# A change to a kernel

A Trainium2 kernel in raw Bass. Each change is traced through the code before it is run; then its result is given, and at the end why.

## The inputs

From the reference program:

~~~python
kernel_name = 'mk_audio_tower_d1_tok_audfeat512_r4_549df8'
~~~

The reference program's inputs, by name, type and shape:

~~~text
x: float32 [32, 1024, 48]
L0_tok_chan_w: float32 [64, 8]
L0_tok_chan_b: float32 [64, 8]
L0_tok_conv_w: float32 [128, 512, 8]
L0_tok_marker: float32 [128]
L0_attn_qkv_w: float32 [384, 128]
L0_attn_qkv_b: float32 [384]
L0_attn_out_w: float32 [128, 128]
L0_attn_out_b: float32 [128]
L0_ffn_Wg: float32 [128, 8]
L0_ffn_bg: float32 [8]
L0_ffn_W1: float32 [8, 128, 128]
L0_ffn_b1: float32 [8, 128]
L0_ffn_W2: float32 [8, 128, 128]
L0_ffn_b2: float32 [8, 128]
~~~

## The kernel

This version passes the check below. Parts that the changes do not touch are left out, as marked.

~~~python
from contextlib import ExitStack
import numpy as np
import concourse.bass as bass
from concourse import mybir
ALU = mybir.AluOpType
ACT = mybir.ActivationFunctionType
F32 = mybir.dt.float32
F32R = mybir.dt.float32r
AX = mybir.AxisListType
P = 128
BATCH, T_RAW, CHANS = 32, 1024, 48
PATCH, PER_CHAN, MAX_CHANS = 8, 8, 64
TOKENS = T_RAW // PATCH
HID = 128
HEADS, HD = 8, 16
EXPERTS = 8
KCH = PATCH * CHANS // P
GB = 4
GROUPS = BATCH // GB
GT = GB * TOKENS
TILES = BATCH + 1
MT = BATCH
EPS = 1e-5
SCALE = HD ** -0.5
XSLOTS = 4
# ... lines 26 to 35 stand in the diff
NCOLS = _columns()
def audio_tower_kernel(nc, xt, convw, consts, wqkv, wo, w1, w2, b2bd, out):
    parts_dram = nc.dram_tensor("parts_dram", [GROUPS, 2, HEADS, 2, HD, GT], F32).ap()
    ctx = ExitStack()
    with ctx:
        def sb(name, shape, dt=F32):
            return ctx.enter_context(nc.sbuf_tensor(name, shape, dt))
        def sem(name):
            return ctx.enter_context(nc.semaphore(name))
        cst = sb("cst", [P, NCOLS])
        def const(name):
            at, n = COLS[name]
            return cst[:, at:at + n]
        conv_sb = sb("conv_sb", [P, KCH, PER_CHAN, HID])
        weff = sb("weff", [P, KCH, HID])
        cbw = sb("cbw", [P, KCH, HID])
        ones = sb("ones", [P, P])
        pe_bias = sb("pe_bias", [P, HID])
        x_sb = sb("x_sb", [P, XSLOTS, KCH, GT])
        h = sb("h", [P, TILES, HID])
        stats = sb("stats", [P, TILES, 6])
        ln_tmp = sb("ln_tmp", [P, 6, TILES])
        rstd = sb("rstd", [P, TILES])
        shift = sb("shift", [P, TILES])
# ... lines 60 to 66 stand in the diff
        rope_a = sb("rope_a", [P, 2, GB, TOKENS])
        rope_b = sb("rope_b", [P, 2, GB, TOKENS])
        q32 = sb("q32", [P, 2, GB, TOKENS])
        k_all = sb("k_all", [P, BATCH, TOKENS])
        v_all = sb("v_all", [P, BATCH, HID])
# ... lines 72 to 98 stand in the diff
        w2_sb = conv_flat[:, EXPERTS * HID:2 * EXPERTS * HID].rearrange("p (e n) -> p e n", e=EXPERTS)
# ... lines 100 to 105 stand in the diff
        gate = x_flat[:, at + TE:at + 2 * TE].rearrange("p (n e) -> p n e", n=TILES)
        gt = x_flat[:, at + 2 * TE:at + 6 * TE].rearrange("p (a n e) -> p a n e", a=4, n=TILES)
# ... lines 108 to 114 stand in the diff
        consts_in = sem("consts_in")
        conv_in = sem("conv_in")
        weights_in = sem("weights_in")
# ... lines 118 to 122 left out
        pool_chain = sem("pool_chain")
# ... lines 124 to 132 left out
        rec_done = sem("rec_done")
# ... lines 134 to 136 left out
        h_done = sem("h_done")
# ... lines 138 to 141 left out
        ready = {k: sem(f"{k}_ready") for k in ("xnT", "q", "qp", "k", "kp", "v", "smk", "out")}
        taken = {k: sem(f"{k}_taken") for k in ("xnT", "q", "qp", "k", "kp", "v", "smk", "out")}
        setup_ready = sem("setup_ready")
        setup_taken = sem("setup_taken")
        marker_set = sem("marker_set")
# ... lines 147 to 153 stand in the diff
        k_stacked = [sem(f"k_stacked{s}") for s in range(2)]
        max_scored = sem("max_scored")
        negm_done = sem("negm_done")
        scored = sem("scored")
        exp_done = sem("exp_done")
        pv_done = sem("pv_done")
        norm_done = sem("norm_done")
# ... lines 161 to 187 left out
        block = ctx.enter_context(nc.Block())
# ... lines 189 to 195 left out
        def _(sp):
            sp.dma_start(cst[:, :], consts).then_inc(consts_in, 16)
# ... lines 198 to 200 left out
            sp.dma_start(wqkv_sb[:, :, :], wqkv).then_inc(weights_in, 16)
            sp.dma_start(wo_sb[:, :], wo).then_inc(weights_in, 16)
# ... lines 203 to 210 left out
            def put(which, g):
                for part in range(2):
                    dst = parts_dram[bass.ds(g, 1), which].rearrange("g h a d n -> g a h d n")[0, part]
                    sp.dma_start(dst, split[:, 2 * which + part, :].bitcast(F32)).then_inc(parts_out[which], 16)
            def stack_q(g, s):
                for e in range(2):
                    for j in range(4):
                        row = P // 2 * e + HD * j
                        src = parts_dram[bass.ds(g, 1), 0].rearrange(
                            "g (r e) a d n -> g e a d r n", e=2)[0, e, j // 2]
                        dst = q_stack[s][row:row + HD, e:HEADS:2, :, :].rearrange("p r b t -> p r (b t)")
                        sp.dma_start(dst.bitcast(F32), src).then_inc(q_stacked[s], 16)
            def stack_k(g, s):
                for e in range(2):
                    src = parts_dram[bass.ds(g, 1), 1].rearrange("g (r e) a d n -> g e (a d) r n", e=2)[0, e]
                    for j in range(2):
                        row = P // 2 * e + 2 * HD * j
                        dst = k_stack[s][row:row + 2 * HD, :, :, :].rearrange("p r b t -> p r (b t)")
                        sp.dma_start(dst.bitcast(F32), src).then_inc(k_stacked[s], 16)
            def hold(signal, value):
                sp.wait_ge(signal, value)
                if not isinstance(value, int):
                    sp.sem_inc(sp_held, 1)
# ... lines 234 to 249 left out
            def store(g):
                sp.wait_ge(y_taken, (g + 1) * EXPERTS)
                sp.dma_start(out[bass.ds(g * GB, GB), 1:TOKENS + 1, :].rearrange("b t c -> t b c"),
                             h[:, bass.ds(g * GB, GB), :]).then_inc(stored, 16)
            with sp.Fori(0, GROUPS, 1) as g:
                store(g)
            sp.wait_ge(y_taken, (GROUPS + 1) * EXPERTS)
            sp.dma_start(out[:, 0, :], h[0:BATCH, MT, :]).then_inc(stored, 16)
            sp.wait_ge(stored, 16 * (GROUPS + 1))
        @block.gpsimd
        def _(pool):
            def hold(signal, value):
                pool.wait_ge(signal, value)
                if not isinstance(value, int):
# ... lines 264 to 271 stand in the diff
                    pool.wait_ge(marker_set, 1)
                pool.tensor_tensor(h[:, bass.ds(g * GB, GB), :], h[:, bass.ds(g * GB, GB), :],
                                   obias[:, :].rearrange("p (a n) -> p a n", a=1).to_broadcast([P, GB, HID]),
                                   ALU.add).then_inc(h_biased, 1)
                for which, halves in ((0, ("q", "qp")), (1, ("k", "kp"))):
                    x32 = q32[:, s] if which == 0 else k_all[:, bass.ds(g * GB, GB), :]
# ... lines 278 to 280 left out
                    hold(taken[halves[0]], g + 1)
                    hold(taken[halves[1]], g + 1)
                    if not isinstance(g, int) or g >= 2:
                        if which == 0:
                            hold(scored, (g - 1) * GB)
                    pool.tensor_tensor(x32, rope_a[:, which], rope_b[:, which],
                                       ALU.add).then_inc(rope_summed, 1)
                    hold(rope_summed, 2 * g + which + 1)
                    if not isinstance(g, int) or g >= 1:
                        hold(parts_out[which], g * 32)
                    pool.tensor_copy(hi, x32).then_inc(rope_high, 1)
# ... lines 292 to 304 stand in the diff
                stage_a(g, 0, False)
                stage_a(g + 1, 1, False)
            def keep(g, s):
                hold(x2t_taken, g + 1)
                pool.tensor_copy(x2T[:, bass.ds(g * GT, GT)], xnT[:, s, :]).then_inc(x2_kept, 1)
# ... lines 310 to 313 left out
            pool.tensor_copy(x2T[:, GROUPS * GT:], xnT[:, 0, 0:P]).then_inc(x2_kept, 1)
            pool.wait_ge(gate_done, 1)
            def regroup(g, s):
                if not isinstance(g, int):
                    hold(wT_ready, g - 1)
                pool.tensor_copy(wgrp[:, s, :].rearrange("p (b e) -> p b e", b=GB),
                                 gate[:, bass.ds(g * GB, GB), :]).then_inc(wgrp_done, 1)
# ... lines 321 to 325 left out
        @block.scalar
        def _(act):
            act.wait_ge(consts_in, 16)
            nc.scalar.copy(ident_r[:, :], const("ident")).then_inc(ident_r_done, 1)
            def root(n):
                act.wait_ge(var_done, n)
                nc.scalar.activation(ln_tmp[:, 5, :], ln_tmp[:, 4, :], ACT.Sqrt).then_inc(std_done, 1)
            root(1)
# ... lines 334 to 355 stand in the diff
                    if b == 0 and not last:
# ... lines 357 to 367 stand in the diff
                act.wait_ge(mq_max, half + 1)
                nc.scalar.activation(pmq[:, half, :], bank(6 + half)[:, 0:P + 1], ACT.Exp,
                                     bias=mq[:, half, 1:2], scale=SCALE,
                                     accum_out=mq[:, half, 2:3]).then_inc(mq_exp, 1)
            root(2)
            def take_x2(g, s):
                act.wait_ge(x2t_ready, g + 1)
                if not isinstance(g, int) or g >= 2:
                    act.wait_ge(x2_kept, g - 1)
                    act.wait_ge(logits_ready, g - 1)
                nc.scalar.copy(xnT[:, s, :], bank(s)).then_inc(x2t_taken, 1)
# ... lines 379 to 386 left out
            nc.scalar.copy(xnT[:, 0, 0:P], bank(0)[:, 0:P]).then_inc(x2t_taken, 1)
            act.wait_ge(gap_done, 1)
            nc.scalar.activation(gs[:, 3, :], gs[:, 2, :], ACT.Exp).then_inc(gap_exp, 1)
            def gelu(n, e, cols, late):
# ... lines 391 to 393 left out
                at, _ = COLS["b1"]
                nc.scalar.activation(hid[:, e % 2, 0:cols], bank(e % 2)[:, 0:cols], ACT.Gelu,
                                     bias=cst[:, at + e:at + e + 1]).then_inc(gelu_done, 1)
            def experts(g, first=False):
                for e in range(EXPERTS):
                    gelu(g * EXPERTS + e, e, GT, not first or e >= 2)
                    if e == 1:
# ... lines 401 to 407 stand in the diff
                experts(g)
            for e in range(EXPERTS):
                gelu(GROUPS * EXPERTS + e, e, BATCH, True)
# ... lines 411 to 417 stand in the diff
            v = nc.vector
            links = [0]
            def link(ins):
                links[0] += 1
# ... lines 422 to 439 stand in the diff
                at, _ = COLS[table]
                for d in range(PER_CHAN):
                    for j in range(KCH):
                        c = at + j * PER_CHAN + d
                        w = cst[:, c:c + 1]
                        if d == 0:
                            ins = v.tensor_scalar(acc[:, j, :], conv_sb[:, j, d, :], w, None, ALU.mult)
                        else:
                            ins = v.scalar_tensor_tensor(out=acc[:, j, :], in0=conv_sb[:, j, d, :], scalar=w,
                                                         in1=acc[:, j, :], op0=ALU.mult, op1=ALU.add)
                    if d < PER_CHAN - 1:
                        link(ins)
                ins.then_inc(weff_done, 1)
            dve.wait_ge(bias_sum, 1)
            v.tensor_tensor(pe_bias[:, :], bank(2)[:, 0:HID], const("pe"), ALU.add).then_inc(pe_bias_done, 1)
            dve.wait_ge(pe_bias_done, 1)
            at, _ = COLS["marker"]
# ... lines 457 to 460 left out
            def tok(g, s):
                dve.wait_ge(tok_done, g + 1)
                v.tensor_tensor(grp(h, g), bank(s).rearrange("p (b n) -> p b n", b=GB),
                                pe_bias[:, :].rearrange("p (a n) -> p a n", a=1).to_broadcast([P, GB, HID]),
                                ALU.add).then_inc(h_done, 1)
                dve.wait_ge(h_done, g + 3)
# ... lines 467 to 474 left out
            def layernorm_scales():
# ... lines 476 to 483 left out
                v.tensor_scalar(t[4], t[1], 1.0 / HID, EPS, ALU.mult, ALU.add).then_inc(var_done, 1)
                norms[0] += 1
                dve.wait_ge(std_done, norms[0])
                link(v.reciprocal(rstd[:, :], t[5]))
                link(v.scalar_tensor_tensor(out=shift[:, :], in0=t[0], scalar=-0.5, in1=rstd[:, :],
                                            op0=ALU.mult, op1=ALU.mult))
            dve.wait_ge(stats_done, GROUPS)
            layernorm_scales()
            def normalize(dst, n):
                return v.tensor_scalar(dst, h[:, bass.ds(n, 1), :].rearrange("p a n -> p (a n)"),
                                       rstd[:, bass.ds(n, 1)], shift[:, bass.ds(n, 1)], ALU.mult, ALU.add)
            normalize(xn[:, 1, 0, :], MT).then_inc(setup_xn, 1)
            dve.wait_ge(setup_ready, 1)
            v.tensor_copy(xnT_m[:, :], bank(3)[:, 0:P]).then_inc(setup_taken, 1)
            bias_at, _ = COLS["bias"]
            v.tensor_scalar(bv_wide[:, :], ones[:, :], cst[:, bias_at + 4:bias_at + 5], None,
                            ALU.mult).then_inc(setup_taken, 1)
# ... lines 501 to 514 stand in the diff
            def make_xn(g, s):
                if not isinstance(g, int) or g >= 2:
                    dve.wait_ge(ready["xnT"], g - 1)
# ... lines 518 to 520 left out
            def take(name, g):
                c = ("q", "qp", "k", "kp").index(name)
                bank_of = {"q": 7, "qp": 6, "k": 7, "kp": 6}[name]
                table = const("cos" if c % 2 == 0 else "sin")
                dst = (rope_a if c % 2 == 0 else rope_b)[:, c // 2]
                dve.wait_ge(ready[name], g + 1)
                if not isinstance(g, int) or g >= 1:
                    dve.wait_ge(rope_summed, 2 * g - 1 + c // 2)
                v.scalar_tensor_tensor(out=dst, in0=bank(bank_of).rearrange("p (b t) -> p b t", b=GB),
                                       scalar=cst[:, bias_at + c:bias_at + c + 1],
                                       in1=table.rearrange("p (a t) -> p a t", a=1).to_broadcast([P, GB, TOKENS]),
                                       op0=ALU.add, op1=ALU.mult).then_inc(taken[name], 1)
            def negmax_of(n, b, s, smk_ready, late):
                dve.wait_ge(max_scored, n + 1)
                v.tensor_reduce(negmax[:, b % 2, :], bank(0, 2).rearrange("p (h t) -> p h t", h=HEADS),
                                AX.X, ALU.max, negate=True).then_inc(row_max, 1)
                dve.wait_ge(row_max, n + 1)
                if smk_ready is not None:
# ... lines 539 to 554 stand in the diff
                v.tensor_tensor(grp(h, g), bank(6).rearrange("p (b n) -> p b n", b=GB), grp(h, g),
                                ALU.add).then_inc(taken["out"], 1)
                dve.wait_ge(taken["out"], g + 2)
                for b in range(GB):
                    ins = v.bn_stats(stats[:, bass.ds(g * GB + b, 1), :].rearrange("p a n -> p (a n)"),
                                     h[:, bass.ds(g * GB + b, 1), :].rearrange("p a n -> p (a n)"))
# ... lines 561 to 565 left out
            negmax_of(0, 0, 0, 1, False)
            def dve_step(g, s):
                static = isinstance(g, int)
# ... lines 569 to 574 stand in the diff
                    norm(n - 1, GB - 1, 1 - s)
                if not last:
# ... lines 577 to 591 stand in the diff
                make_xn(g + 2, s)
            with_xn(0, 0)
            with dve.Fori(1, GROUPS - 4, 2) as g:
# ... lines 595 to 599 left out
            norm(BATCH - 1, 3, 1)
            take_out(GROUPS - 1)
            for half in range(2):
                dve.wait_ge(mq_step, half + 1)
                link(v.tensor_reduce(mq[:, half, 0:1], bank(6 + half)[:, 0:P + 1], AX.X, ALU.max))
                v.tensor_scalar(mq[:, half, 1:2], mq[:, half, 0:1], -SCALE, None,
                                ALU.mult).then_inc(mq_max, 1)
            for half in range(2):
                dve.wait_ge(mq_exp, half + 1)
                link(v.reciprocal(mq[:, half, 3:4], mq[:, half, 2:3]))
                v.tensor_scalar(pmq[:, half, :], pmq[:, half, :], mq[:, half, 3:4], None,
                                ALU.mult).then_inc(mq_norm, 1)
# ... lines 612 to 616 left out
            link(v.tensor_tensor(mq_sel[:, :, :],
                                 bank(6)[:, 0:BATCH * HEADS].rearrange("p (b h) -> p b h", b=BATCH),
                                 const("headmask").rearrange("p (a h) -> p a h", a=1)
                                 .to_broadcast([P, BATCH, HEADS]), ALU.mult))
            v.tensor_reduce(attT_m[:, :], mq_sel[:, :, :], AX.X, ALU.add).then_inc(mq_att, 1)
            dve.wait_ge(mq_step, 5)
            link(v.tensor_tensor(h[0:BATCH, MT, :], bank(7)[0:BATCH, 0:HID], h[0:BATCH, MT, :], ALU.add))
            link(v.bn_stats(stats[:, MT, :], h[:, MT, :]))
            dve.wait_ge(stats_done, 2 * GROUPS)
            layernorm_scales()
            def x2(g, s):
                if not isinstance(g, int) or g >= 2:
                    dve.wait_ge(x2t_ready, g - 1)
                for b in range(GB):
                    ins = normalize(xn[:, s, b, :], g * GB + b)
                ins.then_inc(x2n_done, 1)
            def take_logits(g, s, n=GB):
# ... lines 634 to 640 stand in the diff
            x2(1, 1)
            take_logits(0, 0)
            with dve.Fori(1, GROUPS - 2, 2) as g:
# ... lines 644 to 648 left out
            normalize(xn[:, 0, 0, :], MT).then_inc(x2n_done, 1)
# ... lines 650 to 652 left out
            def wide(t):
                return t.rearrange("p (n a) -> p n a", a=1).to_broadcast([P, TILES, EXPERTS])
            rank = const("rank").rearrange("p (a e) -> p a e", a=1).to_broadcast([P, TILES, EXPERTS])
# ... lines 656 to 665 left out
            v.tensor_tensor(gs[:, 2, :], gs[:, 1, :], gs[:, 0, :], ALU.subtract).then_inc(gap_done, 1)
# ... lines 667 to 674 left out
            def add_y(m, e, g, tiles, rows):
                dve.wait_ge(y_ready, m + 1)
                for b in range(tiles):
                    t = h[0:rows, bass.ds(g * GB + b, 1), :].rearrange("p a n -> p (a n)")
                    w = gate[0:rows, bass.ds(g * GB + b, 1), e]
                    ins = v.scalar_tensor_tensor(out=t, in0=bank(2 + e % 2)[0:rows, b * P:b * P + P],
# ... lines 681 to 696 left out
        def _(pe):
            mm = nc.tensor.matmul
# ... lines 699 to 705 left out
            def tok(g, slot, landed):
                pe.wait_ge(x_in[slot], landed)
                pe.wait_ge(h_done, g + 1)
                for b in range(GB):
                    for j in range(KCH):
                        ins = mm(bank(slot % 2)[:, b * P:(b + 1) * P], x_sb[:, slot, j, b * P:(b + 1) * P],
# ... lines 712 to 716 left out
            ident = const("ident")
            pe.wait_ge(setup_xn, 1)
            nc.tensor.transpose(bank(3)[:, 0:P], xn[:, 1, 0, :], ident).then_inc(setup_ready, 1)
            pe.wait_ge(setup_taken, 2)
# ... lines 721 to 727 stand in the diff
                if not isinstance(g, int) or g >= 1:
                    pe.wait_ge(taken["kp"], g)
                    pe.wait_ge(taken["out"], g - 1 if not isinstance(g, int) or g >= 2 else 1)
                for b in range(GB):
                    ins = nc.tensor.transpose(bank(6)[:, b * P:(b + 1) * P], xn[:, s, b, :], ident)
                ins.then_inc(ready["xnT"], 1)
            AFTER = {"q": "smk", "qp": "xnT", "k": "q", "kp": "qp", "v": "k", "smk": "v"}
            def project(name, g, s):
                if name != "q":
                    pe.wait_ge(taken[AFTER[name]], g + 1)
                else:
                    pe.wait_ge(taken["xnT"], g + 1)
                    if not isinstance(g, int) or g >= 1:
                        pe.wait_ge(taken["smk"], g)
                c = ("q", "qp", "k", "kp").index(name)
                mm(bank(7 if c % 2 == 0 else 6), wqkv_sb[:, c, :], xnT[:, s, :], start=True,
                   stop=True).then_inc(ready[name], 1)
            def project_v(g, s):
                pe.wait_ge(taken["k"], g + 1)
                for b in range(GB):
                    ins = mm(bank(7)[:, b * P:(b + 1) * P], xnT[:, s, b * P:(b + 1) * P], wqkv_sb[:, 4, :],
                             start=True, stop=True)
                ins.then_inc(ready["v"], 1)
            def marker_scores(g, s):
# ... lines 752 to 758 stand in the diff
                pe.wait_ge(norm_done, (g + 1) * GB)
# ... lines 760 to 766 stand in the diff
                    pe.wait_ge(q_stacked[s], landed[0])
                    pe.wait_ge(k_stacked[s], landed[1])
                if not (isinstance(n, int) and n == 0):
                    pe.wait_ge(negm_done, n)
                for hd in range(HEADS):
                    ins = mm(bank(hd // 4)[:, hd % 4 * P:(hd % 4 + 1) * P], q_stack[s][:, hd, b, :],
                             k_stack[s][:, hd // 2, b, :], start=True, stop=True)
                ins.then_inc(max_scored, 1)
            def score(n, b, s, late):
                pe.wait_ge(negm_done, n + 1)
                if not (isinstance(n, int) and n == 0):
                    pe.wait_ge(exp_done, n)
                if late:
                    pe.wait_ge(norm_done, n - 1)
                nm = negm[b % 2]
                for r in range(HEADS // 2):
                    at = r % 2 * 2 * P
                    mm(bank(2 + r // 2)[:, at:at + 2 * P], k_stack[s][:, r, b, :],
                       q_stack[s][:, 2 * r:2 * r + 2, b, :], start=True, stop=False)
                    for e in range(2):
                        mm(bank(2 + r // 2)[:, at + e * P:at + (e + 1) * P],
                           nm[:, 2 * r + e:2 * r + e + 1].to_broadcast([P, P]), ident_r[:, :],
                           start=False, stop=(e == 1))
# ... lines 790 to 810 stand in the diff
                    return 16 * NQ * (g // 2 + 1), 16 * NK * (g // 2 + 1)
                return (g - s) * (8 * NQ) + 16 * NQ, (g - s) * (8 * NK) + 16 * NK
            pe.wait_ge(ident_r_done, 1)
# ... lines 814 to 820 left out
            def step(g, s):
                static = isinstance(g, int)
# ... lines 823 to 826 left out
                score(n, 0, s, not first)
                score_max(n + 1, 1, s, None)
# ... lines 829 to 835 stand in the diff
                score(n + 1, 1, s, not first)
# ... lines 837 to 858 stand in the diff
            for half in range(2):
                for b in range(16):
                    mm(bank(6 + half)[:, 0:P], qm_shift[:, 120 - HEADS * b:248 - HEADS * b],
                       k_all[:, 16 * half + b, :], start=(b == 0), stop=(b == 15))
                mm(bank(6 + half)[:, P:P + 1], qm_tiled[:, :, :].rearrange("p a h -> p (a h)"), qm[:, 1:2],
                   start=True, stop=True).then_inc(mq_step, 1)
            pe.wait_ge(norm_done, BATCH)
            for half in range(2):
                pe.wait_ge(mq_norm, half + 1)
                nc.tensor.transpose(bank(4)[:, half * P:(half + 1) * P], pmq[:, half, 0:P], ident)
                ins = mm(bank(5)[0:1, half * P:(half + 1) * P], pmq[:, half, P:P + 1], ident,
# ... lines 870 to 875 stand in the diff
                ins = mm(bank(6)[:, b * HEADS:(b + 1) * HEADS], v_all[:, b, :],
                         pmqT[:, :, :].rearrange("p a n -> p (a n)")[:, b * HEADS:(b + 1) * HEADS],
                         start=False, stop=(b == BATCH - 1), skip_group_check=True)
            ins.then_inc(mq_step, 1)
            pe.wait_ge(mq_att, 1)
            mm(bank(7)[0:BATCH, 0:HID], attT_m[:, :], wo_sb[:, :], start=True, stop=True).then_inc(mq_step, 1)
            def x2(g, s):
                pe.wait_ge(x2n_done, g + 1)
                if not isinstance(g, int) or g >= 2:
                    pe.wait_ge(x2t_taken, g - 1)
# ... lines 886 to 898 stand in the diff
            gate_logits(0, 0)
            with pe.Fori(1, GROUPS - 2, 2) as g:
# ... lines 901 to 906 left out
            nc.tensor.transpose(bank(0)[:, 0:P], xn[:, 0, 0, :], ident).then_inc(x2t_ready, 1)
# ... lines 908 to 917 left out
            def expert_out(n, e, tiles, rows, late):
# ... lines 919 to 921 left out
                for b in range(tiles):
                    ins = mm(bank(2 + e % 2)[0:rows, b * P:(b + 1) * P], hid[:, e % 2, b * P:b * P + rows],
                             w2_sb[:, e, :], start=True, stop=True)
                ins.then_inc(y_ready, 1)
            def gates_up(g, s, tiles, rows, late):
                if tiles == GB:
# ... lines 928 to 930 left out
                src = wgrp[:, s, :] if tiles == GB else gate[0:BATCH, MT, :]
                idn = ident if tiles == GB else cst[0:BATCH, COLS["ident"][0]:COLS["ident"][0] + BATCH]
                mm(bank(5)[0:tiles * EXPERTS, 0:rows], src, idn, start=True, stop=True).then_inc(wT_ready, 1)
            def second_bias(g, s, tiles, rows, late):
# ... lines 935 to 941 stand in the diff
                for e in range(EXPERTS):
                    n = g * EXPERTS + e
                    if e < EXPERTS - 1:
                        hidden(n + 1, e + 1, g, cols, not first or e >= 1)
                    elif nexts is not None:
                        hidden(n + 1, 0, g + 1, nexts, True)
                    expert_out(n, e, tiles, rows, not first or e >= 2)
                    if e == 0:
                        gates_up(g, s, tiles, rows, not first)
                    if e == 2:
                        second_bias(g, s, tiles, rows, not first)
# ... lines 953 to 961 left out
def kernel(**inputs):
# ... lines 963 to 967 left out
    conv = a["L0_tok_conv_w"].reshape(HID, MAX_CHANS, PER_CHAN, PATCH)[:, :CHANS]
    conv = conv.transpose(3, 1, 2, 0).reshape(KCH, P, PER_CHAN, HID).transpose(1, 0, 2, 3)
    def chan(t):
        return np.tile(t[:CHANS], (PATCH, 1)).reshape(KCH, P, PER_CHAN).transpose(1, 0, 2).reshape(P, -1)
    def rows(t):
        return np.broadcast_to(t, (P, t.shape[-1]))
    pos = np.arange(TOKENS, dtype=f)[:, None]
    freq = np.exp(-(f(2) * np.arange(HID // 2, dtype=f)[None] / f(HID)) * np.log(f(10000.0)))
    angle = pos * freq
    pe = np.stack([np.sin(angle), np.cos(angle)], -1).reshape(TOKENS, HID)
    half = HD // 2
    inv = f(1) / f(10000.0) ** (np.arange(0, HD, 2, dtype=f) / f(HD))
    angle = np.arange(1, TOKENS + 1, dtype=f)[None] * inv[:, None]
    cos, sin = np.cos(angle), np.sin(angle)
    sin[:half // 2] *= -1
# ... lines 983 to 989 stand in the diff
    bias = np.stack([b[0], b[0][swap], b[1], b[1][swap], b[2]], 1)
    parts = {
        "pe": pe, "cos": cos, "sin": sin, "ident": np.eye(P, dtype=f), "headmask": head.astype(f),
        "headrows": headrows, "rank": rows(np.arange(EXPERTS, 0, -1, dtype=f)),
# ... lines 994 to 999 stand in the diff
        b2bd[t * EXPERTS:(t + 1) * EXPERTS, t] = a["L0_ffn_b2"]
    arrays = {
        "xt": x, "convw": conv, "consts": np.concatenate([parts[n] for n in COLS], 1).astype(f),
        "wqkv": wqkv, "wo": a["L0_attn_out_w"].T, "w1": a["L0_ffn_W1"].transpose(1, 0, 2),
        "w2": a["L0_ffn_W2"].transpose(1, 0, 2), "b2bd": b2bd,
    }
    arrays = {n: np.ascontiguousarray(t) for n, t in arrays.items()}
# ... lines 1007 to 1009 left out
    out = nc.dram_tensor("out", (BATCH, TOKENS + 1, HID), F32, kind="ExternalOutput").ap()
# ... lines 1011 to 1013 left out
~~~

## The check

Each version is built for the chip and then run in the instruction-level simulator with its race detector on. The run must end, and the outputs must be finite and agree with the reference within bounds. A version can fail by a data race, a semaphore race, a deadlock, NaN or inf, wrong values, a read of memory that it has not written, or a refusal by the build. The simulator fills memory that was never written with NaN and refuses most reads of bytes that still belong to an earlier tile.

## Change 1, to the kernel above

~~~diff
--- before.py
+++ after.py
@@ -26,10 +26,10 @@
 COLS = {}
 def _columns():
     at = 0
-    for name, n in (("pe", HID), ("cos", TOKENS), ("sin", TOKENS), ("ident", P), ("headmask", HEADS),
+    for name, n in (("wg", EXPERTS), ("pe", HID), ("cos", TOKENS), ("sin", TOKENS), ("ident", P), ("headmask", HEADS),
                     ("headrows", P), ("rank", EXPERTS), ("cw", KCH * PER_CHAN), ("cb", KCH * PER_CHAN),
-                    ("marker", HID), ("bias", 5), ("ob", HID), ("bg", EXPERTS), ("wg", EXPERTS),
-                    ("b1", EXPERTS)):
+                    ("marker", HID), ("bias", 5), ("ob", HID), ("bg", EXPERTS),
+                    ("b1", EXPERTS), ("parity", 2), ("low_key", 1), ("hide_high", 1)):
         COLS[name] = (at, n)
         at += n
     return at
@@ -60,7 +60,6 @@
         wqkv_sb = sb("wqkv_sb", [P, 5, HID])
         wo_sb = sb("wo_sb", [P, HID])
         ident_r = sb("ident_r", [P, P], F32R)
-        ones_head = sb("ones_head", [P, 2, 32])
         xn = sb("xn", [P, 2, GB, HID])
         xnT = sb("xnT", [P, 2, GT])
         xnT_m = sb("xnT_m", [P, P])
@@ -72,27 +71,29 @@
         split = sb("split", [P, 4, GT], F32R)
         q_stack = [sb(f"q_stack{s}", [P, HEADS, GB, TOKENS], F32R) for s in range(2)]
         k_stack = [sb(f"k_stack{s}", [P, HEADS // 2, GB, TOKENS], F32R) for s in range(2)]
-        v_pad = sb("v_pad", [P, 2, GB, HEADS // 2, 64])
+        v_fix = sb("v_fix", [P, 2, GB, HID])
         smk_sb = sb("smk_sb", [P, 2, GB, HEADS])
         negmax = sb("negmax", [P, 2, HEADS])
         negm = [sb(f"negm{s}", [P, P], F32R) for s in range(2)]
         probs = sb("probs", [P, 2, HEADS, TOKENS])
         pmk = sb("pmk", [P, 2, TOKENS])
-        rec = sb("rec", [P, 2, TOKENS])
-        attT = sb("attT", [P, 2, GB, TOKENS])
+        pmk_hid = sb("pmk_hid", [P, 2, TOKENS], F32R)
+        pmk_parts = sb("pmk_parts", [P, 2, TOKENS], F32R)
+        rec = sb("rec", [P, 2, 2, TOKENS])
+        attT = sb("attT", [P, 2, GB, 2, TOKENS])
+        wo_head = sb("wo_head", [P, 2, HID])
         obias = sb("obias", [P, HID])
-        bv_wide = sb("bv_wide", [P, P])
         qm = sb("qm", [P, 2])
         km_pad = sb("km_pad", [P, P])
         qm_shift = sb("qm_shift", [P, 2 * 120 + HEADS])
-        qm_tiled = sb("qm_tiled", [P, P // HEADS, HEADS])
+        vm_heads, bv_wide = cbw[:, 0, :], cbw[:, 1, :]
+        qm_tiled = cbw[:, 2, :].rearrange("p (a h) -> p a h", h=HEADS)
         vm_row = sb("vm_row", [1, HID])
-        vm_heads = sb("vm_heads", [P, HID])
+        vm_hid = sb("vm_hid", [P, HID], F32R)
+        vm_parts = sb("vm_parts", [P, HID], F32R)
+        one_parts = sb("one_parts", [P, HID], F32R)
         mq = sb("mq", [P, 2, 4])
-        pmq = sb("pmq", [P, 2, P + 1])
-        pmqT = sb("pmqT", [P, 2, P])
         pmm = sb("pmm", [1, 2, P])
-        mq_sel = sb("mq_sel", [P, BATCH, HEADS])
         attT_m = sb("attT_m", [P, BATCH])
         conv_flat = conv_sb[:, :, :, :].rearrange("p a b c -> p (a b c)")
         w1_sb = conv_flat[:, 0:EXPERTS * HID].rearrange("p (e n) -> p e n", e=EXPERTS)
@@ -100,6 +101,9 @@
         b2_sb = conv_flat[:, 2 * EXPERTS * HID:(2 * EXPERTS + GB) * HID].rearrange("p (b n) -> p b n", b=GB)
         x_flat = x_sb[:, :, :, :].rearrange("p a b c -> p (a b c)")
         x2T = x_flat[:, 0:TILES * P]
+        pmq = x_flat[:, 0:2 * (P + 1)].rearrange("p (a n) -> p a n", a=2)
+        pmqT = x_flat[:, 3 * P:5 * P].rearrange("p (a n) -> p a n", a=2)
+        mq_sel = x_flat[:, 5 * P:5 * P + BATCH * HEADS].rearrange("p (b h) -> p b h", b=BATCH)
         TE = TILES * EXPERTS
         at = TILES * P
         logits = x_flat[:, at:at + TE].rearrange("p (n e) -> p n e", n=TILES)
@@ -108,7 +112,7 @@
         gs = x_flat[:, at + 6 * TE:at + 7 * TE].rearrange("p (a n) -> p a n", a=8)
         hid = probs[:, :, :, :].rearrange("p a b c -> p a (b c)")[:, :, 0:GT]
         wgrp = sb("wgrp", [P, 2, GB * EXPERTS])
-        wgrpT = sb("wgrpT", [P, 2, P])
+        wgrpT = sb("wgrpT", [P, P])
         banks = ctx.enter_context(nc.psum_tensor("banks", [P, 8, 512], F32))
         def bank(n, k=1):
             return banks[:, n:n + k, :].rearrange("p a b -> p (a b)")
@@ -147,7 +151,8 @@
         ident_r_done = sem("ident_r_done")
         q_split = sem("q_split")
         k_split = sem("k_split")
-        v_padded = sem("v_padded")
+        v_kept = sem("v_kept")
+        pmk_split = sem("pmk_split")
         h_biased = sem("h_biased")
         parts_out = [sem(f"parts_out{s}") for s in range(2)]
         q_stacked = [sem(f"q_stacked{s}") for s in range(2)]
@@ -264,8 +269,6 @@
                     pool.sem_inc(pool_held, 1)
             for s in range(2):
                 pool.memset(q_stack[s][:, :, :, :].bitcast(F32), 0.0).then_inc(pool_memsets, 1)
-            pool.memset(v_pad[:, :, :, :, :], 0.0).then_inc(pool_chain, 1)
-            pool.wait_ge(pool_chain, 1)
             def stage_a(g, s, first):
                 hold(xn_done, g + 1)
                 if first:
@@ -292,13 +295,7 @@
                     hold(rope_high, 2 * g + which + 1)
                     pool.tensor_tensor(lo, x32, hi, ALU.subtract).then_inc(done, 1)
                 hold(taken["v"], g + 1)
-                if not isinstance(g, int) or g >= 2:
-                    hold(pv_done, (g - 1) * GB)
-                for e in range(2):
-                    src = v_all[:, bass.ds(g * GB, GB), :].rearrange(
-                        "p b (r e d) -> p b r e d", e=2, d=HD)[:, :, :, e, :]
-                    ins = pool.tensor_copy(v_pad[:, s, :, :, 48 * e:48 * e + HD], src)
-                ins.then_inc(v_padded, 1)
+                pool.tensor_copy(v_all[:, bass.ds(g * GB, GB), :], v_fix[:, s]).then_inc(v_kept, 1)
             stage_a(0, 0, True)
             stage_a(1, 1, False)
             with pool.Fori(2, GROUPS - 1, 2) as g:
@@ -334,22 +331,26 @@
             def take_xnT(g, s):
                 act.wait_ge(ready["xnT"], g + 1)
                 nc.scalar.copy(xnT[:, s, :], bank(6)).then_inc(taken["xnT"], 1)
-            def take_v(g):
+            def take_v(g, s):
                 act.wait_ge(ready["v"], g + 1)
-                nc.scalar.copy(v_all[:, bass.ds(g * GB, GB), :],
-                               bank(7).rearrange("p (b n) -> p b n", b=GB)).then_inc(taken["v"], 1)
+                if not isinstance(g, int) or g >= 2:
+                    act.wait_ge(v_kept, g - 1)
+                nc.scalar.copy(v_fix[:, s], bank(7).rearrange("p (b n) -> p b n", b=GB)).then_inc(taken["v"], 1)
             def take_smk(g, s):
                 act.wait_ge(ready["smk"], g + 1)
-                nc.scalar.copy(smk_sb[:, s].rearrange("p b h -> p (b h)"),
-                               bank(7)[:, 0:GB * HEADS]).then_inc(taken["smk"], 1)
+                nc.scalar.copy(smk_sb[:, s], bank(7).rearrange("p (b n) -> p b n", b=GB)[:, :, 0:HEADS]
+                               ).then_inc(taken["smk"], 1)
             def exps(n, b, late):
                 act.wait_ge(scored, n + 1)
                 if late:
                     act.wait_ge(pv_done, n - 1)
                 nc.scalar.activation(probs[:, b % 2].rearrange("p h t -> p (h t)"), bank(2, 2),
                                      ACT.Exp, scale=SCALE)
-                nc.scalar.activation(pmk[0:HEADS, b % 2, :], bank(4 + b % 2)[0:HEADS, 256:384],
-                                     ACT.Exp, scale=SCALE).then_inc(exp_done, 1)
+                mk = bank(4 + b % 2)[:, 256:384]
+                nc.scalar.activation(pmk[:, b % 2, :], mk, ACT.Exp, scale=SCALE)
+                at, _ = COLS["hide_high"]
+                nc.scalar.activation(pmk_hid[:, b % 2, :], mk, ACT.Exp, bias=cst[:, at:at + 1],
+                                     scale=SCALE).then_inc(exp_done, 1)
             def step(g, s):
                 last = isinstance(g, int) and g == GROUPS - 1
                 for b in range(GB):
@@ -357,11 +358,11 @@
                         take_xnT(g + 1, 1 - s)
                     exps(g * GB + b, b, not isinstance(g, int) or g * GB + b >= 2)
                     if b == 1 and not last:
-                        take_v(g + 1)
+                        take_v(g + 1, 1 - s)
                     if b == 2 and not last:
                         take_smk(g + 1, 1 - s)
             take_xnT(0, 0)
-            take_v(0)
+            take_v(0, 0)
             take_smk(0, 0)
             groups(act, step)
             for half in range(2):
@@ -401,7 +402,7 @@
                         act.wait_ge(wT_ready, g + 1)
                         if not first:
                             act.wait_ge(b2_ready, g)
-                        nc.scalar.copy(wgrpT[0:GB * EXPERTS, 0, :],
+                        nc.scalar.copy(wgrpT[0:GB * EXPERTS, :],
                                        bank(5)[0:GB * EXPERTS, 0:P]).then_inc(wT_taken, 1)
             experts(0, True)
             with act.Fori(1, GROUPS, 1) as g:
@@ -411,7 +412,7 @@
                 if e == 1:
                     act.wait_ge(wT_ready, GROUPS + 1)
                     act.wait_ge(b2_ready, GROUPS)
-                    nc.scalar.copy(wgrpT[0:EXPERTS, 0, 0:BATCH],
+                    nc.scalar.copy(wgrpT[0:EXPERTS, 0:BATCH],
                                    bank(5)[0:EXPERTS, 0:BATCH]).then_inc(wT_taken, 1)
         @block.vector
         def _(dve):
@@ -422,18 +423,14 @@
                 ins.then_inc(dve_chain, 1)
                 dve.wait_ge(dve_chain, links[0])
             v.memset(ones[:, :], 1.0).then_inc(h_done, 1)
-            v.memset(ones_head[:, :, :], 0.0).then_inc(h_done, 1)
+            v.memset(xnT_m[:, :], 0.0).then_inc(h_done, 1)
             v.memset(km_pad[:, :], 0.0).then_inc(taken["out"], 1)
             v.memset(qm_shift[:, :], 0.0)
-            v.memset(vm_heads[:, :], 0.0)
-            v.memset(pmk[:, :, :], 0.0)
-            v.memset(wgrpT[:, :, :], 0.0)
+            v.memset(wgrpT[:, :], 0.0)
             for s in range(2):
                 v.memset(negm[s][:, :].bitcast(F32), 0.0)
-            link(v.memset(h[:, MT, :], 0.0))
-            for e in range(2):
-                ins = v.memset(ones_head[:, e, HD * e:HD * e + HD], 1.0)
-            ins.then_inc(memsets_done, 1)
+            v.memset(h[:, MT, :], 0.0).then_inc(memsets_done, 1)
+            dve.wait_ge(memsets_done, 1)
             dve.wait_ge(consts_in, 16)
             dve.wait_ge(conv_in, 16)
             for table, acc in (("cb", cbw), ("cw", weff)):
@@ -501,14 +498,24 @@
             dve.wait_ge(setup_ready, 2)
             v.tensor_tensor(qm[:, 0:1], bank(3)[:, 0:1], cst[:, bias_at:bias_at + 1], ALU.add)
             link(v.tensor_tensor(qm[:, 1:2], bank(3)[:, 1:2], cst[:, bias_at + 2:bias_at + 3], ALU.add))
-            v.tensor_scalar(km_pad[:, 0:HEADS], const("headmask"), qm[:, 1:2], None, ALU.mult)
+            v.tensor_scalar(km_pad[:, :].rearrange("p (a n) -> p a n", a=4)[:, :, 0:HEADS],
+                            const("headmask").rearrange("p (a h) -> p a h", a=1).to_broadcast([P, 4, HEADS]),
+                            qm[:, 1:2], None, ALU.mult)
             v.tensor_scalar(qm_shift[:, 120:120 + HEADS], const("headmask"), qm[:, 0:1], None, ALU.mult)
             v.tensor_scalar(qm_tiled[:, :, :],
                             const("headmask").rearrange("p (a h) -> p a h", a=1).to_broadcast([P, 16, HEADS]),
                             qm[:, 0:1], None, ALU.mult)
             v.tensor_copy(vm_row[:, :], bank(3)[0:1, 128:256])
-            at, _ = COLS["headrows"]
-            v.tensor_tensor(vm_heads[0:HEADS, :], bank(3)[0:HEADS, 128:256], cst[0:HEADS, at:at + P], ALU.mult)
+            at, _ = COLS["low_key"]
+            low_key = cst[:, at:at + 1]
+            link(v.tensor_tensor(vm_heads[:, :], bank(3)[:, 128:256], const("headrows"), ALU.mult))
+            v.scalar_tensor_tensor(out=one_parts[:, :], in0=const("headrows"), scalar=low_key,
+                                   in1=const("headrows"), op0=ALU.mult, op1=ALU.subtract)
+            link(v.tensor_scalar(vm_hid[:, :], vm_heads[:, :], low_key, None, ALU.mult))
+            v.tensor_tensor(vm_parts[:, :], vm_hid[:, :], vm_heads[:, :], ALU.subtract)
+            at, _ = COLS["parity"]
+            for e in range(2):
+                v.tensor_scalar(wo_head[:, e, :], wo_sb[:, :], cst[:, at + e:at + e + 1], None, ALU.mult)
             v.tensor_tensor(obias[:, :], bank(3)[:, 256:384], const("ob"), ALU.add).then_inc(marker_set, 1)
             dve.wait_ge(marker_set, 1)
             v.tensor_tensor(h[0:BATCH, MT, :], h[0:BATCH, MT, :], obias[0:BATCH, :], ALU.add)
@@ -539,16 +546,22 @@
                     dve.wait_ge(taken["smk"], smk_ready)
                 if late:
                     dve.wait_ge(scored, n - 1)
-                v.scalar_tensor_tensor(out=negm[b % 2][:, 0:HEADS], in0=smk_sb[:, s, b, :], scalar=-1.0,
-                                       in1=negmax[:, b % 2, :], op0=ALU.mult, op1=ALU.min
+                wide = [t.rearrange("p (a h) -> p a h", a=1).to_broadcast([P, 4, HEADS])
+                        for t in (smk_sb[:, s, b, :], negmax[:, b % 2, :])]
+                v.scalar_tensor_tensor(out=negm[b % 2][:, :].rearrange("p (a n) -> p a n", a=4)[:, :, 0:HEADS],
+                                       in0=wide[0], scalar=-1.0, in1=wide[1], op0=ALU.mult, op1=ALU.min
                                        ).then_inc(negm_done, 1)
+            def split_pmk(n, b):
+                dve.wait_ge(exp_done, n + 1)
+                v.tensor_tensor(pmk_parts[:, b % 2, :], pmk_hid[:, b % 2, :], pmk[:, b % 2, :], ALU.subtract
+                                ).then_inc(pmk_split, 1)
             def norm(n, b, s):
                 dve.wait_ge(pv_done, n + 1)
                 od = bank(4 + b % 2)
-                v.reciprocal(rec[:, b % 2, :], od[:, 128:256]).then_inc(rec_done, 1)
+                v.reciprocal(rec[:, b % 2].rearrange("p e t -> p (e t)"), od[:, 256:512]).then_inc(rec_done, 1)
                 dve.wait_ge(rec_done, n + 1)
-                v.tensor_tensor(attT[:, s, b, :], od[:, 0:128], rec[:, b % 2, :], ALU.mult
-                                ).then_inc(norm_done, 1)
+                v.tensor_tensor(attT[:, s, b].rearrange("p e t -> p (e t)"), od[:, 0:256],
+                                rec[:, b % 2].rearrange("p e t -> p (e t)"), ALU.mult).then_inc(norm_done, 1)
             def take_out(g):
                 dve.wait_ge(ready["out"], g + 1)
                 dve.wait_ge(h_biased, g + 1)
@@ -569,6 +582,7 @@
                 first, last = static and g == 0, static and g == GROUPS - 1
                 n = g * GB
                 negmax_of(n + 1, 1, s, None, not first)
+                split_pmk(n, 0)
                 if not last:
                     take("q", g + 1)
                 if not first:
@@ -577,15 +591,18 @@
                     take("qp", g + 1)
                     take("k", g + 1)
                 negmax_of(n + 2, 2, s, None, True)
+                split_pmk(n + 1, 1)
                 if not last:
                     take("kp", g + 1)
                 norm(n, 0, s)
                 negmax_of(n + 3, 3, s, None, True)
+                split_pmk(n + 2, 2)
                 if not first:
                     take_out(g - 1)
                 norm(n + 1, 1, s)
                 if not last:
                     negmax_of(n + 4, 0, 1 - s, g + 2, True)
+                split_pmk(n + 3, 3)
                 norm(n + 2, 2, s)
             def with_xn(g, s):
                 dve_step(g, s)
@@ -634,7 +651,7 @@
                 dve.wait_ge(logits_ready, g + 1)
                 at, _ = COLS["bg"]
                 v.tensor_tensor(logits[:, bass.ds(g * GB, n), :],
-                                bank(2 + s)[:, 0:n * EXPERTS].rearrange("p (b e) -> p b e", b=n),
+                                bank(2 + s)[:, 0:n * P].rearrange("p (b e) -> p b e", b=n)[:, :, 0:EXPERTS],
                                 const("bg").rearrange("p (a e) -> p a e", a=1).to_broadcast([P, n, EXPERTS]),
                                 ALU.add).then_inc(logits_taken, 1)
             x2(0, 0)
@@ -721,7 +738,7 @@
             pe.wait_ge(weights_in, 32)
             mm(bank(3)[:, 0:1], wqkv_sb[:, 0, :], xnT_m[:, 0:1], start=True, stop=True)
             mm(bank(3)[:, 1:2], wqkv_sb[:, 2, :], xnT_m[:, 0:1], start=True, stop=True)
-            mm(bank(3)[0:HEADS, 128:256], xnT_m[:, 0:HEADS], wqkv_sb[:, 4, :], start=True, stop=True)
+            mm(bank(3)[:, 128:256], xnT_m[:, 0:1].to_broadcast([P, P]), wqkv_sb[:, 4, :], start=True, stop=True)
             mm(bank(3)[:, 256:384], bv_wide[:, :], wo_sb[:, :], start=True, stop=True).then_inc(setup_ready, 1)
             def transposes(g, s):
                 pe.wait_ge(xn_done, g + 1)
@@ -752,7 +769,7 @@
                 pe.wait_ge(taken["v"], g + 1)
                 pe.wait_ge(q_split, g + 1)
                 for b in range(GB):
-                    ins = mm(bank(7)[:, b * HEADS:(b + 1) * HEADS], q32[:, s, b, :], km_pad[:, 0:HEADS],
+                    ins = mm(bank(7)[:, b * P:(b + 1) * P], q32[:, s, b, :], km_pad[:, :],
                              start=True, stop=True)
                 ins.then_inc(ready["smk"], 1)
             def project_out(g, s, last=False):
@@ -760,7 +777,9 @@
                 if not last:
                     pe.wait_ge(taken["kp"], g + 3)
                 for b in range(GB):
-                    ins = mm(bank(6)[:, b * P:(b + 1) * P], attT[:, s, b, :], wo_sb[:, :], start=True, stop=True)
+                    for e in range(2):
+                        ins = mm(bank(6)[:, b * P:(b + 1) * P], attT[:, s, b, e, :], wo_head[:, e, :],
+                                 start=(e == 0), stop=(e == 1))
                 ins.then_inc(ready["out"], 1)
             def score_max(n, b, s, landed):
                 if landed is not None:
@@ -790,21 +809,19 @@
                 mk = bank(4 + b % 2)[:, 256:384]
                 mm(mk, km_pad[:, :], q32[:, s, b, :], start=True, stop=False)
                 mm(mk, nm[:, :], ident_r[:, :], start=False, stop=True).then_inc(scored, 1)
-            def weigh(n, b, s, vp):
+            def weigh(n, b, s):
                 pe.wait_ge(exp_done, n + 1)
-                if vp is not None:
-                    pe.wait_ge(v_padded, vp)
+                pe.wait_ge(pmk_split, n + 1)
                 od = bank(4 + b % 2)
-                at, _ = COLS["headrows"]
                 for part in range(2):
-                    col = slice(part * P, (part + 1) * P)
-                    mm(od[:, col], vm_heads[:, :] if part == 0 else const("headrows"), pmk[:, b % 2, :],
-                       start=True, stop=False)
-                    for e in range(2):
-                        for r in range(HEADS // 2):
-                            w = v_pad[:, s, b, r, 32 * e:32 * e + 32] if part == 0 else ones_head[:, e, :]
-                            ins = mm(od[32 * r:32 * r + 32, col], w, probs[:, b % 2, 2 * r + e, :],
-                                     start=False, stop=(e == 1))
+                    col = slice(part * 2 * P, (part + 1) * 2 * P)
+                    mm(od[:, col].rearrange("p (e t) -> p e t", e=2), (vm_parts, one_parts)[part][:, :],
+                       pmk_parts[:, b % 2:b % 2 + 1, :].to_broadcast([P, 2, TOKENS]), start=True, stop=False)
+                    for r in range(HEADS // 2):
+                        w = v_fix[:, s, b, 32 * r:32 * r + 32] if part == 0 else ones[:, 0:32]
+                        ins = mm(od[32 * r:32 * r + 32, col], w,
+                                 probs[:, b % 2, 2 * r:2 * r + 2, :].rearrange("p e t -> p (e t)"),
+                                 start=False, stop=True)
                 ins.then_inc(pv_done, 1)
             def landed(g, s):
                 if isinstance(g, int):
@@ -829,7 +846,7 @@
                 if not last:
                     project("q", g + 1, 1 - s)
                 if not first:
-                    weigh(n - 1, GB - 1, 1 - s, None)
+                    weigh(n - 1, GB - 1, 1 - s)
                 if not last:
                     project("qp", g + 1, 1 - s)
                     project("k", g + 1, 1 - s)
@@ -837,22 +854,22 @@
                 score_max(n + 2, 2, s, None)
                 if not last:
                     project("kp", g + 1, 1 - s)
-                weigh(n, 0, s, g + 1)
+                weigh(n, 0, s)
                 if not last:
                     project_v(g + 1, 1 - s)
                 score(n + 2, 2, s, True)
                 score_max(n + 3, 3, s, None)
                 if not first:
                     project_out(g - 1, 1 - s, last)
-                weigh(n + 1, 1, s, None)
+                weigh(n + 1, 1, s)
                 if not last:
                     marker_scores(g + 1, 1 - s)
                 score(n + 3, 3, s, True)
                 if not last:
                     score_max(n + 4, 0, 1 - s, landed(g + 1, 1 - s))
-                weigh(n + 2, 2, s, None)
+                weigh(n + 2, 2, s)
             groups(pe, step)
-            weigh(BATCH - 1, 3, 1, None)
+            weigh(BATCH - 1, 3, 1)
             pe.wait_ge(taken["out"], GROUPS)
             project_out(GROUPS - 1, 1, True)
             pe.wait_ge(taken["out"], GROUPS + 1)
@@ -870,6 +887,7 @@
                          start=True, stop=True)
             ins.then_inc(mq_step, 1)
             pe.wait_ge(mq_copied, 1)
+            pe.wait_ge(v_kept, GROUPS)
             mm(bank(6)[:, 0:BATCH * HEADS], vm_row[:, :], pmm[:, :, :].rearrange("p a n -> p (a n)"),
                start=True, stop=False, skip_group_check=True)
             for b in range(BATCH):
@@ -886,13 +904,14 @@
                 for b in range(GB):
                     ins = nc.tensor.transpose(bank(s)[:, b * P:(b + 1) * P], xn[:, s, b, :], ident)
                 ins.then_inc(x2t_ready, 1)
+            wg_at, _ = COLS["wg"]
             def gate_logits(g, s, tiles=GB):
                 pe.wait_ge(x2t_taken, g + 1)
                 if not isinstance(g, int) or g >= 1:
                     pe.wait_ge(logits_taken, g)
                 for b in range(tiles):
-                    ins = mm(bank(2 + s)[:, b * EXPERTS:(b + 1) * EXPERTS], xnT[:, s, b * P:(b + 1) * P],
-                             const("wg"), start=True, stop=True)
+                    ins = mm(bank(2 + s)[:, b * P:(b + 1) * P], xnT[:, s, b * P:(b + 1) * P],
+                             cst[:, wg_at:wg_at + P], start=True, stop=True)
                 ins.then_inc(logits_ready, 1)
             x2(0, 0)
             x2(1, 1)
@@ -935,7 +954,7 @@
                 pe.wait_ge(wT_taken, g + 1)
                 if late:
                     pe.wait_ge(b2_taken, g)
-                mm(bank(4)[0:rows, 0:tiles * P], wgrpT[:, 0, 0:rows],
+                mm(bank(4)[0:rows, 0:tiles * P], wgrpT[:, 0:rows],
                    b2_sb[:, 0:tiles, :].rearrange("p b n -> p (b n)"), start=True,
                    stop=True).then_inc(b2_ready, 1)
             def experts(g, s, tiles, rows, cols, first, nexts):
@@ -983,7 +1002,8 @@
     cos, sin = (np.tile(t, (P // half, 1)) for t in (cos, sin))
     head = np.arange(P)[:, None] // HD == np.arange(HEADS)[None]
     headrows = np.zeros((P, P), f)
-    headrows[:HEADS] = head.T
+    for block in range(4):
+        headrows[32 * block:32 * block + HEADS] = head.T
     swap = np.arange(P) ^ (half // 2)
     w, b = a["L0_attn_qkv_w"].reshape(3, P, HID), a["L0_attn_qkv_b"].reshape(3, P)
     wqkv = np.stack([w[0], w[0][swap], w[1], w[1][swap], w[2]]).transpose(2, 0, 1)
@@ -994,6 +1014,9 @@
         "cw": chan(a["L0_tok_chan_w"]), "cb": chan(a["L0_tok_chan_b"]),
         "marker": rows(a["L0_tok_marker"]), "bias": bias, "ob": rows(a["L0_attn_out_b"]),
         "bg": rows(a["L0_ffn_bg"]), "wg": a["L0_ffn_Wg"], "b1": a["L0_ffn_b1"].T,
+        "parity": np.stack([np.arange(P) // HD % 2 == e for e in range(2)], 1).astype(f),
+        "low_key": (np.arange(P) // 64 == 1).astype(f)[:, None],
+        "hide_high": np.where(np.arange(P) // 32 % 2 == 0, f(-1e30), f(0))[:, None],
     }
     b2bd = np.zeros((P, GB, HID), f)
     for t in range(GB):
~~~

### Trace

1. The diff in order.
 - `_columns`: `wg` moves to column 0; `parity`, `low_key`, `hide_high` are added.
 - SBUF: `ones_head` and `v_pad` go; `v_fix`, `pmk_hid`, `pmk_parts`, `wo_head`, `vm_hid`, `vm_parts`, `one_parts` arrive; `rec` and `attT` double; `wgrpT` halves. `vm_heads`, `bv_wide`, `qm_tiled` become views of `cbw`; `pmq`, `pmqT`, `mq_sel` views of `x_flat`.
 - Semaphores: `v_padded` becomes `v_kept`; `pmk_split` is new.
 - GpSimd: the `v_pad` memset, its `pool_chain` wait and the `pv_done` hold go; `v_fix` is copied to `v_all`.
 - ScalarE: `take_v` writes `v_fix`; `take_smk` reads strided; `exps` gains a third activation.
 - VectorE: memsets, marker setup, `negmax_of`, `split_pmk`, `norm`, `take_logits`.
 - TensorE: marker value, `marker_scores`, `project_out`, `weigh`, `gate_logits`, a `v_kept` wait.
 - Host: replicated `headrows`, three constants.

2. Space. Changes in bytes per partition: −256 −8192 +4096 (`v_fix`) +1024 (`rec`) +4096 (`attT`) +1024 (`wo_head`) −1536 (three `cbw` views) +2048 (`pmk_*`) +1536 (`vm_*`, `one_parts`) −3080 (three `x_flat` views) −512 +16 = +264. The total:
 - `cst` 3972, conv_sb 12288, weff and cbw 3072, ones and pe_bias 1024, `x_sb` 24576, `h` 16896, stats and ln_tmp 1584, rstd and shift 264: 63676.
 - wqkv 2560, wo and ident_r 1024, xn and xnT 8192, xnT_m 512, rope and q32 12288, k_all and v_all 32768, split 8192, stacks 49152: 178364.
 - v_fix 4096, smk, negmax and negm 1344, probs 8192, pmk three 3072, rec 2048, attT 8192, wo_head and obias 1536, qm, km_pad, qm_shift and vm_row 2024, three parts 1536, mq, pmm and attT_m 1184, wgrp pair 768: 212356.
 The Trainium skill's SBUF page gives about 208 KiB usable. That leaves about 500 bytes; rounding odd sizes to 32 costs about 124. It fits.

3. Does a `cbw` view overwrite live data? `cbw` feeds the bias sum. VectorE passes `dve.wait_ge(bias_sum, 1)` before the later writes to `bv_wide`, `qm_tiled` and `vm_heads`. No printed line reads `cbw` by its own name afterwards.

4. Do the `x_flat` views meet `x_sb` or `x2T`? `pmq` is columns 0:258, `pmqT` 384:640, `mq_sel` 640:896: disjoint. They are written in the marker-query phase, after token embedding. `x2T` is written after `hold(x2t_taken, g + 1)`, whose chain runs back to VectorE's `x2`, behind `dve.wait_ge(mq_step, 5)`. TensorE's reads of `pmqT` end before that step, and the `mq_sel` reduction incremented `mq_att`, which TensorE awaited. Ordered.

5. Setup. `memsets_done` is incremented once before and once now, and the new `dve.wait_ge(memsets_done, 1)` stands where `link` waited. `h_done` still gets two early increments, so `dve.wait_ge(h_done, g + 3)` keeps its count. `wo_head` reads `wo_sb`, a DMA target: TensorE waits `weights_in` 32 before raising `setup_ready` to 2, which VectorE awaits. `vm_heads` is linked before `vm_hid`, and `vm_hid` before `vm_parts`. The later `marker_set` and its wait follow all the setup writes on VectorE. All partitions of bank 3 columns 128:256 are written by the broadcast matmul before being multiplied with `headrows`.

6. Is the split arithmetic right? Rows 32a..32a+7 each hold heads 0..7. `low_key` is 1 from row 64, so `vm_parts` is −vm rounded in blocks 0,1 and (rounded vm − vm) = −low in blocks 2,3. `hide_high` makes `exp` zero in blocks 0,2, so `pmk_parts` is −high there and −low in blocks 1,3. The four products sum to pmk·vm. `one_parts` is −1 in blocks 0,1 and 0 later, giving high + low. Signs agree. Rows outside the eight have `mk` = 0, exp 1, finite, times a zero of `headrows`. The removed `pmk` memset is covered: all 128 rows are now written.

7. Heads. For r, `v_fix[..., 32r:32r+32]` against heads 2r and 2r+1 gives 256 columns. A row is valid only where its head parity equals e, and `wo_head[:, e]` zeroes the other rows. An invalid row's denominator mixes one head's token sum with the other head's marker weight; could it be zero? That needs both to underflow in fp32, that is, score gaps near 90; layer-normed inputs make that unlikely, not excluded.

8. PSUM bits in bank 4 + b%2. Part 0 starts over columns 0:256, all quadrants; the r matmuls add. Part 1's start clears the whole bank's bits, but nothing adds to part 0 afterwards. Does part 1 overwrite `mk` (256:384) before ScalarE has read it twice? `exp_done` sits on the last of three activations, and `weigh` waits `exp_done, n + 1`. The next `score` into this bank waits `norm_done, n - 1`, so the tile two back was normalised. The PSUM page's accumulation rule is met. Operands are F32R with F32R, then F32 with F32, the same mix as the `mk` group.

9. Does `take_v` overwrite live `v_fix`? In step g, `take_v(g+1, 1-s)` replaces group g−1 and follows `exps(4g+1)`, which waited `pv_done` ≥ 4g: tile 4g−1, the last of group g−1, is weighed. It also waits `v_kept` ≥ g, so GpSimd has copied groups 0..g−1. At g=1: `pv_done` 4, `v_kept` 1. At g=6: 24 and 6. TensorE's read of `v_fix` follows `taken["v"]`, awaited in `marker_scores`. The final read of `v_all` waits `v_kept` 8 = GROUPS. Closed.

10. `pmk_parts[b%2]` is rewritten by `split_pmk(n)` after `exps(n)`, which waited `pv_done` n−1, so `weigh(n-2)` has read it. `pmk` and `pmk_hid` follow the same chain.

11. Deadlock, middle step with n = 4g.
 - `split_pmk(n)` needs `exps(n)`, hence `score(n)`, whose negmax and norm(n−2) were issued in the preceding VectorE step. It does not need `take("q")`.
 - `split_pmk(n+1)` needs `score(n+1)`, which waits norm(n−1), earlier on VectorE, and stands before `project("kp")`.
 - `split_pmk(n+2)` follows norm(n), which `score(n+2)` needs. ScalarE's intervening `take_v` needs `project_v` after `weigh(n)`, whose split is done.
 - `split_pmk(n+3)` follows norm(n+1); `take_smk` needs `marker_scores`, after `weigh(n+1)`, whose split is done.
 - `weigh(n+3)` comes next step or in the tail, after its split. No cycle; the last step only drops work.

12. Remaining shapes. `negm` and `km_pad` take [P,4,8] writes at stride 32 over a zeroed background, and the per-head broadcasts of `nm` in `score` still use columns 0..7. `marker_scores` fills 4×128 columns, exactly bank 7; `take_smk` takes 8 of each 128. `cst[:, wg_at:wg_at + P]` is columns 0:128, all loaded; `take_logits` takes the first 8, also for n=1. `norm` has one PSUM tensor input. `wgrpT[:, 0:rows]` stays two-dimensional; stale tail rows meet zero rows of `b2bd`.

13. Removed waits. The dropped `pv_done` hold guarded `v_pad` only; `q32` keeps its `scored` hold. SP's waits before stacking are in lines left out, but the diff does not alter them; other `pool_chain` uses are not shown.

14. Nothing printed fails. The riskiest new access is the `v_fix` overwrite, closed by `exps`' `pv_done` wait together with `act.wait_ge(v_kept, g - 1)`. Residual risk lies in the narrow space margin, hidden lines and the mismatched denominators. The forecast is a pass.

Verdict before the run: it passes the check (chance of passing: 83 in 100).

### Result

The version passed the check.

## Why change 1 passed

A near version failed with a data race:

~~~text
RaceCondition: Single-core race (core 0)
READ(v_all) without proper synchronization with prior op WRITE(v_all) which is Pool instruction #71, but this READ is only synchronized with Pool instructions through #70.
Prior Instruction I-433 :  PL TensorCopy out=[dt.float32@v_all_set:R[Pool_tmp_434][[4096, 128], [1, 512]]] in=[dt.float32@v_fix_set+512:[[1024, 128], [1, 512]]]  update:S[v_kept]++1
Current Instruction I-3290 :  PE Matmult out=[dt.float32@banks_set+3296:[[4096, 128], [1, 8]]] in=[dt.float32@x_sb_set+608:[[6144, 128], [1, 8]], dt.float32@v_all_set+3584:[[4096, 128], [1, 128]]] start_tensor_calc=False stop_tensor_calc=False tile_size=(128, 128) tile_position=(0, 0) 
~~~

From that version to this one:

~~~diff
--- before.py
+++ after.py
@@ -888,4 +888,5 @@
             ins.then_inc(mq_step, 1)
             pe.wait_ge(mq_copied, 1)
+            pe.wait_ge(v_kept, GROUPS)
             mm(bank(6)[:, 0:BATCH * HEADS], vm_row[:, :], pmm[:, :, :].rearrange("p a n -> p (a n)"),
                start=True, stop=False, skip_group_check=True)
~~~

The change moves the last write of `v_all` from ScalarE to GpSimd. In the passing kernel `take_v` wrote `v_all` and raised `taken["v"]`, which TensorE waited on in `marker_scores`. Now that increment vouches only for `v_fix`; the copy `pool.tensor_copy(v_all[...], v_fix[:, s])` follows and raises `v_kept`. TensorE's marker-query matmuls read `v_all[:, b, :]`, so they need their own wait: `pe.wait_ge(v_kept, GROUPS)`, met at 8, after all eight groups.

The near version lacked exactly that line. Its message pairs Pool I-433, reading `v_fix_set+512` (slot 1), with TensorE I-3290, reading `v_all_set+3584`. 3584 = 28 × 128, so the batch is 28, the first of group 7. TensorE was ordered only through Pool #70; the copy is #71. What carried it to #70 is likely the preceding `lo` subtraction reached through the stacking DMAs, whose waits are left out.

The rule comes from the message and the architecture page: engines run independently, and only a semaphore orders a cross-engine read.

The reuse of `v_fix` is guarded by `act.wait_ge(v_kept, g - 1)` against GpSimd's read, and by the `pv_done` wait in `exps` against TensorE's. No chip run is shown.

The trace in hindsight. The forecast was right. Step 9 decided it: it followed `v_fix` into `v_all` and named the wait for `v_kept` at 8 = GROUPS, the very line the near version lacked. Step 14 ranked the `v_fix` overwrite above that `v_all` read. The byte total 212356 and the counts 24 and 6 recompute. Steps 3 and 13 leaned on left-out lines and step 7 on a guess about the inputs; the pass settles these only for the checked inputs in the simulator.

To carry over. When a buffer's writer moves to another engine behind a staging copy, check every late reader of the final buffer for a wait on the new copy's semaphore, because the old semaphore now covers only the staging buffer.
